# A change to a kernel

A Trainium2 kernel in raw Bass. Each change is traced through the code before it is run; then its result is given, and at the end why.

## The inputs

From the reference program:

~~~python
kernel_name = 'mk_flamingo_gated_d1_seqx_r4_f7bd2b'
_drawn_inputs = setup_inputs
def setup_inputs(seed: int=0):
    np.random.seed(seed)
    _w = jnp.asarray
    def _rec_inputs():
        import jax
        import jax.numpy as jnp
        _rk = jax.random.key(seed)
        x = 7.22e-05 + 1 * jax.random.normal(jax.random.fold_in(_rk, 1), (8, 256, 512), jnp.float32)
        _lenS = 256 - jax.random.randint(jax.random.fold_in(_rk, 7), (8,), 0, max(1, 256 // 4) + 1, jnp.int32)
        _lenS2 = 256 - jax.random.randint(jax.random.fold_in(_rk, 8), (8,), 0, max(1, 256 // 4) + 1, jnp.int32)
        _ctx_2048P = jax.random.normal(jax.random.fold_in(_rk, 11), (8, 16, 512), jnp.float32)
        _ctx_2048c = jax.random.dirichlet(jax.random.fold_in(_rk, 511), 0.3 * jnp.ones((16,), jnp.float32), (8, 256))
        _ctx_2048t = jnp.einsum('bsk,bkd->bsd', _ctx_2048c, _ctx_2048P)
        _ctx_2048t = _ctx_2048t * jax.lax.rsqrt(jnp.mean(jnp.square(_ctx_2048t)) + 1e-12) * 0.953939
        ctx_2048 = 4.13588e-05 + 0.999923 * (_ctx_2048t + 0.3 * jax.random.normal(jax.random.fold_in(_rk, 611), (8, 256, 512), jnp.float32))
        _g = jax.random.normal(jax.random.fold_in(_rk, 9001), (2, 1), jnp.float32)
        _g = jnp.sign(_g) * jnp.maximum(jnp.abs(_g), 1.0) + (_g == 0) * 1.0
        g_xattn = _g[0]
        g_ffn = _g[1]
        return (x, ctx_2048, g_xattn, g_ffn)
    x, ctx_2048, g_xattn, g_ffn = _rec_inputs()
    def _L0_xattn_setup():
        import jax, jax.numpy as jnp
        import numpy as np
        N_HEAD = 8
        key = jax.random.key(seed)
        k1, k2, k3 = jax.random.split(key, 3)
        B, D, L = (4, 256, 512)
        q = jax.random.normal(k1, (B, D, L), dtype=jnp.float32)
        k = jax.random.normal(k2, (B, D, L), dtype=jnp.float32)
        v = jax.random.normal(k3, (B, D, L), dtype=jnp.float32)
        gamma = jnp.ones((), dtype=jnp.float32)
        return {'q': q, 'k': k, 'v': v, 'gamma': gamma}
    _L0_xattn_all = _L0_xattn_setup()
    _L0_xattn_in = {k: v for k, v in _L0_xattn_all.items() if k in ('gamma',)}
    del _L0_xattn_all
    def _L0_ffn_setup():
        import jax, jax.numpy as jnp
        import numpy as np
        FP8 = jnp.float8_e4m3fn
        key = jax.random.key(seed)
        k1, k2 = jax.random.split(key)
        input1 = jax.random.normal(k1, (2, 1024, 512), dtype=jnp.float32)
        input2 = jax.random.normal(k2, (512, 512), dtype=jnp.float32)
        scale = jnp.array(0.5, dtype=jnp.float32)
        scale1 = jnp.array(0.5, dtype=jnp.float32)
        return {'input1': input1, 'input2': input2, 'scale': scale, 'scale1': scale1}
    _L0_ffn_all = _L0_ffn_setup()
    _L0_ffn_in = {k: v for k, v in _L0_ffn_all.items() if k in ('input2', 'scale', 'scale1')}
    del _L0_ffn_all
    return {'x': x, 'ctx_2048': ctx_2048, 'g_xattn': g_xattn, 'g_ffn': g_ffn, 'L0_xattn_gamma': _L0_xattn_in['gamma'], 'L0_ffn_input2': _L0_ffn_in['input2'], 'L0_ffn_scale': _L0_ffn_in['scale'], 'L0_ffn_scale1': _L0_ffn_in['scale1']}
def setup_inputs(seed=0):
    import zlib
    import numpy as np
    out = dict(_drawn_inputs(seed))
    spreads = {}
    factors = {}
    for name, (base, spread) in spreads.items():
        noise = np.random.default_rng([zlib.crc32(name.encode()), seed]).standard_normal(out[name].shape)
        drawn = base * np.exp(spread * noise) if base else spread * noise
        out[name] = jnp.asarray(drawn.astype(out[name].dtype))
    for name, factor in factors.items():
        out[name] = (out[name] * factor).astype(out[name].dtype)
    return out
~~~

## The kernel

This version passes the check below. Parts that the changes do not touch are left out, as marked.

~~~python
from contextlib import ExitStack
import concourse.bass as bass
from concourse import mybir
F32 = mybir.dt.float32
F32R = mybir.dt.float32r
BF16 = mybir.dt.bfloat16
U32 = mybir.dt.uint32
ALU = mybir.AluOpType
ACT = mybir.ActivationFunctionType
AX = mybir.AxisListType.X
P = 128
L = 512
D = 32
IMAGES, CHANNELS = 8, 256
TILES = IMAGES * CHANNELS // P
HEADS_PER_TILE = P // D
PAIR = 2
STEPS = TILES * HEADS_PER_TILE // PAIR
CHUNKS = L // P
UNITS = PAIR * CHUNKS
SLOTS = 2 * HEADS_PER_TILE
ONES_ROW = 3 * D
Q_HI, Q_LO, K_HI, K_LO = range(4)
STACKED = ((Q_HI, K_HI), (Q_LO, K_HI), (Q_HI, K_LO))
STACK_DMAS = PAIR * len(STACKED)
LN_EPS = 1e-5
SM_SCALE = float(D) ** -0.5
DMA = 16
EXPONENT_BITS = 0x7F800000
ROUND_AT = 1.5 * 2.0 ** 20
ROUND_LEAST = ROUND_AT * 2.0 ** -6
FP8_MAX = 448.0
HUGE = 3.0e38
FIRST_STEP, LOOP_FIRST, LOOPS, LAST_STEP = -6, 10, 4, STEPS + 10
BODY = 4
def upto(eng, sem, count, i, per_loop):
    if i is None:
        if count > 0:
            eng.wait_ge(sem, count)
    else:
        assert count > 0
        eng.wait_ge(sem, i * per_loop + count)
def runs(index, i, n, per_loop):
    if i is None:
        return 0 <= index < n
    assert index >= 0 and index + per_loop * (LOOPS - 1) < n
    return True
def steps(eng, step):
    for s in range(FIRST_STEP, LOOP_FIRST):
        step(s, None)
    with eng.Fori(0, LOOPS) as i:
        for s in range(LOOP_FIRST, LOOP_FIRST + BODY):
            step(s, i)
    for s in range(LOOP_FIRST + BODY * LOOPS, LAST_STEP):
        step(s, None)
def build(nc, x, ctx_in, g_xattn, g_ffn, gamma, w_in, scale_in, scale1_in, out):
# ... lines 57 to 60 left out
    def tile_of(dram, t, i):
        return dram[t, :, :] if i is None else dram[bass.ds(i * 2 + t, 1), :, :].rearrange("a p l -> (a p) l")
    es = ExitStack()
    with es:
        def sb(name, shape, dt=F32):
            return es.enter_context(nc.sbuf_tensor(name, shape, dt))
        def pb(name):
            return es.enter_context(nc.psum_tensor(name, [P, L], F32))
        def sem(name):
            return es.enter_context(nc.semaphore(name))
        stack = sb("stack", [P, 2, SLOTS, L], F32R)
        q_stack, k_stack = stack[:, 0, :, :], stack[:, 1, :, :]
        probs = sb("probs", [P, 2, HEADS_PER_TILE, CHUNKS, L])
        x_in = sb("x_in", [P, 2, L])
# ... lines 75 to 79 left out
        o_sb = sb("o_sb", [P, 2, L])
# ... lines 81 to 83 left out
        x_res = sb("x_res", [P, 2, L])
        x1 = sb("x1", [P, 2, L])
        z = sb("z", [P, 2, L])
        magic = sb("magic", [P, 2, L])
        q8 = sb("q8", [P, 2, L], BF16)
        q8_t = sb("q8_t", [P, 2, CHUNKS, P], BF16)
        y_sb = sb("y_sb", [P, 2, L])
        den_col = sb("den_col", [P, 2, L * HEADS_PER_TILE // P])
        neg_max = sb("neg_max", [P, 2, UNITS])
        max_rows = sb("max_rows", [UNITS, 2, P])
        stats = sb("stats", [P, 4, nc.vector.BN_STATS_DIM])
        moments = sb("moments", [P, 4, 2])
        rstd = sb("rstd", [P, 4, 1])
        minus_half = sb("minus_half", [P, 1])
        eps = sb("eps", [P, 1])
        biggest = sb("biggest", [P, 2, 3])
        ffn_gain = sb("ffn_gain", [P, 2, 1])
        scalars = sb("scalars", [P, 5])
        gates = sb("gates", [P, 2])
        recips = sb("recips", [P, 2])
        att_gain = sb("att_gain", [P, 1])
        ffn_scale = sb("ffn_scale", [P, 2])
# ... lines 106 to 109 left out
        ident = sb("ident", [P, P])
        ident16 = sb("ident16", [P, P], BF16)
        ones = sb("ones", [P, D])
# ... lines 113 to 116 left out
        ps_small = pb("ps_small")
# ... lines 118 to 121 left out
        res_loaded = [sem(f"res_loaded{n}") for n in range(2)]
# ... lines 123 to 127 left out
        y_sb_free = [sem(f"y_sb_free{n}") for n in range(2)]
        small_loaded = sem("small_loaded")
# ... lines 130 to 133 left out
        v_t_ready = sem("v_t_ready")
        pv_done = sem("pv_done")
        q8_t_ready = sem("q8_t_ready")
        y_ready = sem("y_ready")
        probs_ready = sem("probs_ready")
        max_rows_ready = sem("max_rows_ready")
        v_t_saved = sem("v_t_saved")
        q8_t_saved = sem("q8_t_saved")
# ... lines 142 to 145 left out
        gates_ready = sem("gates_ready")
# ... lines 147 to 149 left out
        q_normed = sem("q_normed")
        inv_ready = sem("inv_ready")
        x1_ready = sem("x1_ready")
        stats2_ready = sem("stats2_ready")
        moments2_ready = sem("moments2_ready")
        z_ready = sem("z_ready")
        exponent_ready = sem("exponent_ready")
        biggest_ready = sem("biggest_ready")
        gain_ready = sem("gain_ready")
        y_added = sem("y_added")
        weights_ready = sem("weights_ready")
        w_chain = sem("w_chain")
        ident16_ready = sem("ident16_ready")
        constants_ready = sem("constants_ready")
        ident_zeroed = sem("ident_zeroed")
        rstd_ready = sem("rstd_ready")
        rstd2_ready = sem("rstd2_ready")
        rstd2_scaled = sem("rstd2_scaled")
        k_lo_ready = sem("k_lo_ready")
        q_lo_ready = sem("q_lo_ready")
        o_normed = sem("o_normed")
        magic_ready = sem("magic_ready")
        rounded_up = sem("rounded_up")
        q8_ready = sem("q8_ready")
        var_ready = sem("var_ready")
        var2_ready = sem("var2_ready")
        block = es.enter_context(nc.Block())
        @block.sync
        def _(sp):
            for n, src in enumerate((g_xattn, g_ffn, gamma, scale_in, scale1_in)):
                sp.dma_start(scalars[:, n:n + 1], src.unsqueeze(0).to_broadcast([P, 1])).then_inc(small_loaded, DMA)
            def step(s, i):
                even, b4 = s % 2 == 0, s % BODY
                t = (s + 6) // 2
                if even and (i is None or t < TILES) and runs(t, i, TILES, 2):
                    upto(sp, q_normed, t - 1, i, 2)
                    sp.dma_start(x_in[:, t % 2, :], tile_of(x_t, t, i)).then_inc(x_loaded[t % 2], DMA)
                    upto(sp, k_hi_ready, t - 1, i, 2)
                    upto(sp, k_lo_ready, t - 1, i, 2)
                    sp.dma_start(c_in[:, t % 2, :], tile_of(c_t, t, i)).then_inc(c_loaded[t % 2], DMA)
                if s == FIRST_STEP + 2:
                    sp.dma_start(w_f[:, :, :], w_k).then_inc(w_loaded, DMA)
                if runs(s + 1, i, STEPS, BODY):
                    n = s + 1
# ... lines 194 to 234 left out
            for n in range(2):
                sp.wait_ge(y_sb_free[n], DMA * (TILES // 2 + 1))
        @block.gpsimd
        def _(pool):
            nc.gpsimd.memset(minus_half[:], -0.5).then_inc(constants_ready, 1)
            nc.gpsimd.memset(eps[:], LN_EPS).then_inc(constants_ready, 1)
            nc.gpsimd.memset(ones[:], 1.0).then_inc(constants_ready, 1)
            nc.gpsimd.memset(ident[:], 0.0).then_inc(ident_zeroed, 1)
            pool.wait_ge(ident_zeroed, 1)
            nc.gpsimd.affine_select(out=ident[:], in_=ident[:], compare_op=ALU.not_equal, fill=1.0, base=0,
                                    pattern=[[-1, P]], channel_multiplier=1).then_inc(constants_ready, 1)
            pool.wait_ge(constants_ready, 4)
            nc.gpsimd.memset(k_stack[ONES_ROW:ONES_ROW + 1, :, :].bitcast(F32), 1.0).then_inc(constants_ready, 1)
            pool.wait_ge(constants_ready, 5)
            for n in range(2):
                nc.gpsimd.memset(y_sb[:, n, 0:1], 0.0).then_inc(y_sb_free[n], DMA)
            pool.wait_ge(small_loaded, 5 * DMA)
            def inverse_deviation(eng_wait, count, i, n, var_sem, done):
                upto(pool, eng_wait, count, i, 2)
                nc.gpsimd.tensor_tensor(rstd[:, n, :], moments[:, n, 1:2], eps[:], ALU.add).then_inc(var_sem, 1)
                upto(pool, var_sem, count, i, 2)
                nc.gpsimd.tensor_tensor(rstd[:, n, :], rstd[:, n, :], minus_half[:], ALU.pow).then_inc(done, 1)
            def step(s, i):
                even = s % 2 == 0
                t = (s + 5) // 2
                if not even and runs(t, i, TILES, 2):
                    inverse_deviation(moments_ready, t + 1, i, t % 2, var_ready, rstd_ready)
                t = (s + 4) // 2
                if even and runs(t, i, TILES, 2):
                    upto(pool, k_hi_ready, t + 1, i, 2)
                    for n in (2 * t - 4, 2 * t - 3):
                        upto(pool, stacked[n % BODY], DMA * STACK_DMAS * (n // BODY + 1), i, DMA * STACK_DMAS)
                    nc.gpsimd.tensor_tensor(k_lo[:, t % 2, :], c_in[:, t % 2, :], k_hi[:, t % 2, :].bitcast(F32),
                                            ALU.subtract).then_inc(k_lo_ready, 1)
                    upto(pool, q_hi_ready, t + 1, i, 2)
                    nc.gpsimd.tensor_tensor(q_lo[:, t % 2, :], x_in[:, t % 2, :], q_hi[:, t % 2, :].bitcast(F32),
                                            ALU.subtract).then_inc(q_lo_ready, 1)
                t = (s - 6) // 2
                if even and runs(t, i, TILES, 2):
                    inverse_deviation(moments2_ready, t + 1, i, 2 + t % 2, var2_ready, rstd2_ready)
                    upto(pool, rstd2_ready, t + 1, i, 2)
                    nc.gpsimd.tensor_tensor(rstd[:, 2 + t % 2, :], rstd[:, 2 + t % 2, :], scalars[:, 3:4],
                                            ALU.mult).then_inc(rstd2_scaled, 1)
                t = (s - 7) // 2
                if not even and runs(t, i, TILES, 2):
                    m, zz = magic[:, t % 2, :], z[:, t % 2, :]
                    upto(pool, magic_ready, t + 1, i, 2)
                    nc.gpsimd.tensor_tensor(zz, zz, m, ALU.add).then_inc(rounded_up, 1)
                    upto(pool, rounded_up, t + 1, i, 2)
                    upto(pool, q8_t_ready, t - 1, i, 2)
                    upto(pool, biggest_ready, t - 1, i, 2)
                    nc.gpsimd.tensor_tensor(q8[:, t % 2, :], zz, m, ALU.subtract).then_inc(q8_ready, 1)
                t = (s - 5) // 2
                if not even and runs(t, i, TILES, 2):
                    upto(pool, o_saved, t + 1, i, 2)
                    upto(pool, inv_broadcast, DMA * (t + 1), i, 2 * DMA)
                    nc.gpsimd.tensor_tensor(o_sb[:, t % 2, :], o_sb[:, t % 2, :], inv_sb[:, t % 2, :],
                                            ALU.mult).then_inc(o_normed, 1)
            steps(pool, step)
        @block.scalar
        def _(act):
            act.wait_ge(small_loaded, 5 * DMA)
            nc.scalar.activation(gates[:], scalars[:, 0:2], ACT.Tanh).then_inc(gates_ready, 1)
            def step(s, i):
                even = s % 2 == 0
                def free_attention_banks():
                    t = (s - 4) // 2
                    if even and runs(t, i, TILES, 2):
                        upto(act, pv_done, t + 1, i, 2)
                        upto(act, x1_ready, t - 1, i, 2)
                        nc.scalar.copy(o_sb[:, t % 2, :], ps_o[:]).then_inc(o_saved, 1)
                        upto(act, den_spread, DMA * (t - 1), i, 2 * DMA)
                        nc.scalar.copy(den_sb[:, t % 2, :], ps_den[:]).then_inc(den_saved, 1)
                def save_max_rows():
                    n = s + 1
                    if runs(n, i, STEPS, BODY):
                        upto(act, max_t_ready, n + 1, i, BODY)
                        if i is not None or n >= 2:
                            upto(act, max_stacked[(n - 2) % BODY], DMA * ((n - 2) // BODY + 1), i, DMA)
                        nc.scalar.copy(max_rows[:, n % 2, :], ps_small[0:UNITS, 0:P]).then_inc(max_rows_ready, 1)
                def split_k():
                    t = (s + 4) // 2
                    if even and runs(t, i, TILES, 2):
                        upto(act, c_loaded[t % 2], DMA * (t // 2 + 1), i, DMA)
                        for n in (2 * t - 4, 2 * t - 3):
                            upto(act, stacked[n % BODY], DMA * STACK_DMAS * (n // BODY + 1), i, DMA * STACK_DMAS)
                        nc.scalar.copy(k_hi[:, t % 2, :], c_in[:, t % 2, :]).then_inc(k_hi_ready, 1)
                def split_q():
                    t = (s + 4) // 2
                    if even and runs(t, i, TILES, 2):
                        upto(act, q_normed, t + 1, i, 2)
                        nc.scalar.copy(q_hi[:, t % 2, :], x_in[:, t % 2, :]).then_inc(q_hi_ready, 1)
                def save_v():
                    t = s // 2
# ... lines 329 to 333 left out
                def save_q8():
                    t = (s - 9) // 2
                    if not even and runs(t, i, TILES, 2):
                        upto(act, q8_t_ready, t + 1, i, 2)
                        nc.scalar.copy(q8_t[:, t % 2, :, :], ps_small.ap().bitcast(BF16)[:, 0:L].rearrange(
                            "p (c r) -> p c r", c=CHUNKS)).then_inc(q8_t_saved, 1)
                def exponentials(u):
                    if runs(s, i, STEPS, BODY):
                        upto(act, st_ready, UNITS * s + u + 1, i, UNITS * BODY)
                        t = s // 2
                        if u == 0:
                            upto(act, pv_done, t - 1, i, 2)
                        nc.scalar.activation(probs[:, t % 2, PAIR * (s % 2) + u // CHUNKS, u % CHUNKS, :],
                                             ps_st[u % 2][:], ACT.Exp, scale=SM_SCALE).then_inc(probs_ready, 1)
                free_attention_banks()
                exponentials(0)
                save_max_rows()
                exponentials(1)
                split_k()
                exponentials(2)
                exponentials(3)
                split_q()
                exponentials(4)
                save_v()
                exponentials(5)
                save_q8()
                exponentials(6)
                exponentials(7)
            steps(act, step)
        @block.vector
        def _(dve):
            dve.wait_ge(constants_ready, 5)
            nc.vector.tensor_copy(ident16[:], ident[:]).then_inc(ident16_ready, 1)
            chain = [0]
            def link(ins):
                chain[0] += 1
                ins.then_inc(w_chain, 1)
                dve.wait_ge(w_chain, chain[0])
            def gains():
                dve.wait_ge(small_loaded, 5 * DMA)
                link(nc.vector.reciprocal(recips[:], scalars[:, 3:5]))
                dve.wait_ge(gates_ready, 1)
                nc.vector.tensor_scalar(att_gain[:], gates[:, 0:1], scalars[:, 2:3], None, ALU.mult)
                link(nc.vector.tensor_scalar(ffn_scale[:, 0:1], gates[:, 1:2], recips[:, 0:1], recips[:, 1:2],
                                             ALU.mult, ALU.mult))
            def round_weights(c):
                w = w_f[:, c, :]
                if c == 0:
                    dve.wait_ge(w_loaded, DMA)
                link(nc.vector.tensor_scalar(w, w, scalars[:, 4:5], None, ALU.mult))
                link(nc.vector.tensor_scalar(w_m[:].bitcast(U32), w.bitcast(U32), EXPONENT_BITS, None,
# ... lines 385 to 394 left out
            def step(s, i):
                even = s % 2 == 0
                def maximum(u):
                    n = s + 2
                    if runs(n, i, STEPS, BODY):
                        upto(dve, s_ready, UNITS * n + u + 1, i, UNITS * BODY)
                        if u == 0:
                            upto(dve, max_t_ready, n - 1, i, BODY)
                        nc.vector.tensor_reduce(neg_max[:, n % 2, u:u + 1], ps_s[u % 2][:], AX, ALU.max,
                                                negate=True).then_inc(maxed, 1)
                def measure_x():
                    t = (s + 5) // 2
                    if not even and runs(t, i, TILES, 2):
                        upto(dve, x_loaded[t % 2], DMA * (t // 2 + 1), i, DMA)
                        nc.vector.bn_stats(stats[:, t % 2, :], x_in[:, t % 2, :]).then_inc(stats_ready, 1)
                        upto(dve, stats_ready, t + 1, i, 2)
                def moments_of_x():
                    t = (s + 5) // 2
                    if not even and runs(t, i, TILES, 2):
                        nc.vector.bn_aggr(moments[:, t % 2, :], stats[:, t % 2, :]).then_inc(moments_ready, 1)
                def normalise_x():
                    t = (s + 4) // 2
                    if even and runs(t, i, TILES, 2):
                        upto(dve, rstd_ready, t + 1, i, 2)
                        nc.vector.tensor_scalar(x_in[:, t % 2, :], x_in[:, t % 2, :], moments[:, t % 2, 0:1],
                                                rstd[:, t % 2, :], ALU.subtract, ALU.mult).then_inc(q_normed, 1)
                def invert_sums():
                    t = (s - 5) // 2
                    if not even and runs(t, i, TILES, 2):
                        upto(dve, den_spread, DMA * (t + 1), i, 2 * DMA)
                        nc.vector.reciprocal(den_col[:, t % 2, :], den_col[:, t % 2, :]).then_inc(inv_ready, 1)
                def add_attention():
                    t = (s - 6) // 2
                    if even and runs(t, i, TILES, 2):
                        upto(dve, o_normed, t + 1, i, 2)
                        upto(dve, y_added, t - 1, i, 2)
                        upto(dve, res_loaded[t % 2], DMA * (t // 2 + 1), i, DMA)
                        nc.vector.scalar_tensor_tensor(out=x1[:, t % 2, :], in0=o_sb[:, t % 2, :], scalar=att_gain[:],
                                                       in1=x_res[:, t % 2, :], op0=ALU.mult,
                                                       op1=ALU.add).then_inc(x1_ready, 1)
                def measure_x1():
                    t = (s - 6) // 2
                    if even and runs(t, i, TILES, 2):
                        upto(dve, x1_ready, t + 1, i, 2)
                        nc.vector.bn_stats(stats[:, 2 + t % 2, :], x1[:, t % 2, :]).then_inc(stats2_ready, 1)
                        upto(dve, stats2_ready, t + 1, i, 2)
                def moments_of_x1():
                    t = (s - 6) // 2
                    if even and runs(t, i, TILES, 2):
                        nc.vector.bn_aggr(moments[:, 2 + t % 2, :], stats[:, 2 + t % 2, :]
                                          ).then_inc(moments2_ready, 1)
                def normalise_x1():
                    t = (s - 7) // 2
                    if not even and runs(t, i, TILES, 2):
                        upto(dve, rstd2_scaled, t + 1, i, 2)
                        nc.vector.tensor_scalar(z[:, t % 2, :], x1[:, t % 2, :], moments[:, 2 + t % 2, 0:1],
                                                rstd[:, 2 + t % 2, :], ALU.subtract, ALU.mult).then_inc(z_ready, 1)
                def powers_of_two():
                    t = (s - 7) // 2
                    if not even and runs(t, i, TILES, 2):
                        upto(dve, z_ready, t + 1, i, 2)
                        nc.vector.tensor_scalar(magic[:, t % 2, :].bitcast(U32), z[:, t % 2, :].bitcast(U32),
                                                EXPONENT_BITS, None, ALU.bitwise_and).then_inc(exponent_ready, 1)
# ... lines 458 to 463 left out
                def gain_of_rows():
                    t = (s - 9) // 2
                    if not even and runs(t, i, TILES, 2):
                        n = t % 2
                        upto(dve, q8_ready, t + 1, i, 2)
                        nc.vector.tensor_reduce(biggest[:, n, 0:1], q8[:, n, :], AX, ALU.max,
                                                apply_absolute_value=True).then_inc(biggest_ready, 1)
                        upto(dve, biggest_ready, t + 1, i, 2)
                        nc.vector.tensor_scalar(biggest[:, n, 1:2], biggest[:, n, 0:1], FP8_MAX, HUGE,
                                                ALU.is_gt, ALU.mult).then_inc(gain_ready, 1)
                        upto(dve, gain_ready, 3 * t + 1, i, 6)
                        nc.vector.tensor_scalar(biggest[:, n, 2:3], biggest[:, n, 1:2], HUGE, None,
                                                ALU.mult).then_inc(gain_ready, 1)
                        upto(dve, gain_ready, 3 * t + 2, i, 6)
                        nc.vector.scalar_tensor_tensor(out=ffn_gain[:, n, :], in0=biggest[:, n, 2:3],
                                                       scalar=biggest[:, n, 2:3], in1=ffn_scale[:, 0:1],
                                                       op0=ALU.subtract, op1=ALU.add).then_inc(gain_ready, 1)
                def add_product():
                    t = (s - 10) // 2
                    if even and runs(t, i, TILES, 2):
                        upto(dve, y_ready, t + 1, i, 2)
                        upto(dve, gain_ready, 3 * t + 3, i, 6)
                        upto(dve, y_sb_free[t % 2], DMA * (t // 2 + 1), i, DMA)
                        nc.vector.scalar_tensor_tensor(out=y_sb[:, t % 2, :], in0=ps_y[:], scalar=ffn_gain[:, t % 2, :],
                                                       in1=x1[:, t % 2, :], op0=ALU.mult,
                                                       op1=ALU.add).then_inc(y_added, 1)
                normalise_x()
                maximum(0)
                add_product()
                invert_sums()
                maximum(1)
                normalise_x1()
                maximum(2)
                add_attention()
                powers_of_two()
                maximum(3)
                measure_x1()
# ... lines 501 to 503 left out
                measure_x()
                maximum(5)
                moments_of_x()
                gain_of_rows()
                maximum(6)
                maximum(7)
                if s == 1:
                    gains()
                if s in (1, 2, 3, 5):
                    round_weights((1, 2, 3, 5).index(s))
            steps(dve, step)
        @block.tensor
        def _(pe):
            pe.wait_ge(constants_ready, 5)
            pe.wait_ge(ident16_ready, 1)
            def step(s, i):
                even = s % 2 == 0
                def scores_t(u):
                    if runs(s, i, STEPS, BODY):
                        slot, c = PAIR * (s % BODY) + u // CHUNKS, u % CHUNKS
                        if u == 0:
                            upto(pe, max_stacked[s % BODY], DMA * (s // BODY + 1), i, DMA)
                        upto(pe, probs_ready, UNITS * s + u - 1, i, UNITS * BODY)
                        nc.tensor.matmul(ps_st[u % 2][:], k_stack[0:ONES_ROW + 1, slot, c * P:(c + 1) * P],
                                         q_stack[0:ONES_ROW + 1, slot, :], start=True, stop=True
                                         ).then_inc(st_ready, 1)
# ... lines 530 to 558 left out
                def transpose_max():
                    n = s + 1
                    if runs(n, i, STEPS, BODY):
                        upto(pe, maxed, UNITS * (n + 1), i, UNITS * BODY)
                        upto(pe, max_rows_ready, n, i, BODY)
                        if even:
                            upto(pe, q8_t_saved, (s - 10) // 2 + 1, i, 2)
                        else:
                            upto(pe, v_t_saved, (s - 1) // 2 + 1, i, 2)
                        nc.tensor.transpose(ps_small[0:UNITS, 0:P], neg_max[:, n % 2, :], ident[:]
# ... lines 569 to 578 left out
                def transpose_q8():
                    t = (s - 9) // 2
                    if not even and runs(t, i, TILES, 2):
                        upto(pe, q8_ready, t + 1, i, 2)
                        upto(pe, max_rows_ready, min(s + 2, STEPS) if i is None else s + 2, i, BODY)
                        upto(pe, v_t_saved, min((s - 1) // 2 + 1, TILES) if i is None else (s - 1) // 2 + 1, i, 2)
                        upto(pe, q8_t_saved, t, i, 2)
                        for c in range(CHUNKS):
                            last = nc.tensor.transpose(ps_small.ap().bitcast(BF16)[:, c * P:(c + 1) * P],
                                                       q8[:, t % 2, c * P:(c + 1) * P], ident16[:])
                        last.then_inc(q8_t_ready, 1)
                def product():
                    t = (s - 9) // 2
                    if not even and runs(t, i, TILES, 2):
                        upto(pe, q8_t_saved, t + 1, i, 2)
                        upto(pe, y_added, t, i, 2)
                        if t == 0:
                            upto(pe, weights_ready, CHUNKS, None, 0)
                        for c in range(CHUNKS):
                            last = nc.tensor.matmul(ps_y[:], q8_t[:, t % 2, c, :], w8[:, c, :],
                                                    start=c == 0, stop=c == CHUNKS - 1)
                        last.then_inc(y_ready, 1)
                for u in range(UNITS):
                    scores_t(u)
                    scores(u)
                    if u == 0:
                        transpose_max()
                    if u % 2 == 1:
                        attend(u // 2)
                    if u == 2:
                        transpose_v()
                    if u == 3:
                        transpose_q8()
                    if u == 5:
                        product()
            steps(pe, step)
_INS = ["x", "ctx_2048", "g_xattn", "g_ffn", "L0_xattn_gamma", "L0_ffn_input2", "L0_ffn_scale", "L0_ffn_scale1"]
def kernel(**inputs):
# ... lines 617 to 622 left out
    for name in _INS:
        a = _np.ascontiguousarray(inputs[name])
        arrays[f"in_{name}"] = a
        args.append(nc.dram_tensor(f"in_{name}", a.shape, _mybir.dt.from_np(a.dtype), kind="ExternalInput").ap())
    args.append(nc.dram_tensor("out_x", (IMAGES, CHANNELS, L), F32, kind="ExternalOutput").ap())
# ... lines 628 to 631 left out
~~~

## The check

Each version is built for the chip and then run in the instruction-level simulator with its race detector on. The run must end, and the outputs must be finite and agree with the reference within bounds. A version can fail by a data race, a semaphore race, a deadlock, NaN or inf, wrong values, a read of memory that it has not written, or a refusal by the build. The simulator fills memory that was never written with NaN and refuses most reads of bytes that still belong to an earlier tile.

## Change 1, to the kernel above

~~~diff
--- before.py
+++ after.py
@@ -4,6 +4,7 @@
 F32 = mybir.dt.float32
 F32R = mybir.dt.float32r
 BF16 = mybir.dt.bfloat16
+F16 = mybir.dt.float16
 U32 = mybir.dt.uint32
 ALU = mybir.AluOpType
 ACT = mybir.ActivationFunctionType
@@ -25,12 +26,14 @@
 STACK_DMAS = PAIR * len(STACKED)
 LN_EPS = 1e-5
 SM_SCALE = float(D) ** -0.5
+CONSTANTS = 7
 DMA = 16
 EXPONENT_BITS = 0x7F800000
 ROUND_AT = 1.5 * 2.0 ** 20
 ROUND_LEAST = ROUND_AT * 2.0 ** -6
 FP8_MAX = 448.0
 HUGE = 3.0e38
+FP16_GUARD = 144.0
 FIRST_STEP, LOOP_FIRST, LOOPS, LAST_STEP = -6, 10, 4, STEPS + 10
 BODY = 4
 def upto(eng, sem, count, i, per_loop):
@@ -86,7 +89,7 @@
         z = sb("z", [P, 2, L])
         magic = sb("magic", [P, 2, L])
         q8 = sb("q8", [P, 2, L], BF16)
-        q8_t = sb("q8_t", [P, 2, CHUNKS, P], BF16)
+        q8_t = sb("q8_t", [P, 2, CHUNKS, P], F16)
         y_sb = sb("y_sb", [P, 2, L])
         den_col = sb("den_col", [P, 2, L * HEADS_PER_TILE // P])
         neg_max = sb("neg_max", [P, 2, UNITS])
@@ -94,9 +97,11 @@
         stats = sb("stats", [P, 4, nc.vector.BN_STATS_DIM])
         moments = sb("moments", [P, 4, 2])
         rstd = sb("rstd", [P, 4, 1])
+        shift = sb("shift", [P, 4, 1])
+        zero = sb("zero", [P, 1])
+        zero16 = sb("zero16", [P, 1], BF16)
         minus_half = sb("minus_half", [P, 1])
         eps = sb("eps", [P, 1])
-        biggest = sb("biggest", [P, 2, 3])
         ffn_gain = sb("ffn_gain", [P, 2, 1])
         scalars = sb("scalars", [P, 5])
         gates = sb("gates", [P, 2])
@@ -134,6 +139,7 @@
         v_t_ready = sem("v_t_ready")
         pv_done = sem("pv_done")
         q8_t_ready = sem("q8_t_ready")
+        nan_ready = sem("nan_ready")
         y_ready = sem("y_ready")
         probs_ready = sem("probs_ready")
         max_rows_ready = sem("max_rows_ready")
@@ -154,7 +160,7 @@
         moments2_ready = sem("moments2_ready")
         z_ready = sem("z_ready")
         exponent_ready = sem("exponent_ready")
-        biggest_ready = sem("biggest_ready")
+        sums_inverted = sem("sums_inverted")
         gain_ready = sem("gain_ready")
         y_added = sem("y_added")
         weights_ready = sem("weights_ready")
@@ -165,6 +171,10 @@
         rstd_ready = sem("rstd_ready")
         rstd2_ready = sem("rstd2_ready")
         rstd2_scaled = sem("rstd2_scaled")
+        shift_product = sem("shift_product")
+        shift_ready = sem("shift_ready")
+        shift2_product = sem("shift2_product")
+        shift2_ready = sem("shift2_ready")
         k_lo_ready = sem("k_lo_ready")
         q_lo_ready = sem("q_lo_ready")
         o_normed = sem("o_normed")
@@ -176,18 +186,19 @@
         block = es.enter_context(nc.Block())
         @block.sync
         def _(sp):
-            for n, src in enumerate((g_xattn, g_ffn, gamma, scale_in, scale1_in)):
-                sp.dma_start(scalars[:, n:n + 1], src.unsqueeze(0).to_broadcast([P, 1])).then_inc(small_loaded, DMA)
             def step(s, i):
                 even, b4 = s % 2 == 0, s % BODY
                 t = (s + 6) // 2
                 if even and (i is None or t < TILES) and runs(t, i, TILES, 2):
-                    upto(sp, q_normed, t - 1, i, 2)
+                    upto(sp, q_lo_ready, t - 1, i, 2)
                     sp.dma_start(x_in[:, t % 2, :], tile_of(x_t, t, i)).then_inc(x_loaded[t % 2], DMA)
                     upto(sp, k_hi_ready, t - 1, i, 2)
                     upto(sp, k_lo_ready, t - 1, i, 2)
                     sp.dma_start(c_in[:, t % 2, :], tile_of(c_t, t, i)).then_inc(c_loaded[t % 2], DMA)
-                if s == FIRST_STEP + 2:
+                if s == FIRST_STEP + 1:
+                    for n, src in enumerate((g_xattn, g_ffn, gamma, scale_in, scale1_in)):
+                        sp.dma_start(scalars[:, n:n + 1], src.unsqueeze(0).to_broadcast([P, 1])
+                                     ).then_inc(small_loaded, DMA)
                     sp.dma_start(w_f[:, :, :], w_k).then_inc(w_loaded, DMA)
                 if runs(s + 1, i, STEPS, BODY):
                     n = s + 1
@@ -237,28 +248,41 @@
         @block.gpsimd
         def _(pool):
             nc.gpsimd.memset(minus_half[:], -0.5).then_inc(constants_ready, 1)
+            nc.gpsimd.memset(zero[:], 0.0).then_inc(constants_ready, 1)
             nc.gpsimd.memset(eps[:], LN_EPS).then_inc(constants_ready, 1)
-            nc.gpsimd.memset(ones[:], 1.0).then_inc(constants_ready, 1)
-            nc.gpsimd.memset(ident[:], 0.0).then_inc(ident_zeroed, 1)
-            pool.wait_ge(ident_zeroed, 1)
-            nc.gpsimd.affine_select(out=ident[:], in_=ident[:], compare_op=ALU.not_equal, fill=1.0, base=0,
-                                    pattern=[[-1, P]], channel_multiplier=1).then_inc(constants_ready, 1)
-            pool.wait_ge(constants_ready, 4)
-            nc.gpsimd.memset(k_stack[ONES_ROW:ONES_ROW + 1, :, :].bitcast(F32), 1.0).then_inc(constants_ready, 1)
-            pool.wait_ge(constants_ready, 5)
-            for n in range(2):
-                nc.gpsimd.memset(y_sb[:, n, 0:1], 0.0).then_inc(y_sb_free[n], DMA)
-            pool.wait_ge(small_loaded, 5 * DMA)
-            def inverse_deviation(eng_wait, count, i, n, var_sem, done):
-                upto(pool, eng_wait, count, i, 2)
+            pool.wait_ge(constants_ready, 3)
+            def constants():
+                nc.gpsimd.memset(ones[:], 1.0).then_inc(constants_ready, 1)
+                nc.gpsimd.memset(zero16[:], 0.0).then_inc(constants_ready, 1)
+                nc.gpsimd.memset(ident[:], 0.0).then_inc(ident_zeroed, 1)
+                pool.wait_ge(ident_zeroed, 1)
+                nc.gpsimd.affine_select(out=ident[:], in_=ident[:], compare_op=ALU.not_equal, fill=1.0, base=0,
+                                        pattern=[[-1, P]], channel_multiplier=1).then_inc(constants_ready, 1)
+                pool.wait_ge(constants_ready, 6)
+                nc.gpsimd.memset(k_stack[ONES_ROW:ONES_ROW + 1, :, :].bitcast(F32), 1.0
+                                 ).then_inc(constants_ready, 1)
+                pool.wait_ge(constants_ready, CONSTANTS)
+                for n in range(2):
+                    nc.gpsimd.memset(y_sb[:, n, 0:1], 0.0).then_inc(y_sb_free[n], DMA)
+            def inverse_deviation(measured, count, i, n, var_sem, done):
+                upto(pool, measured, count, i, 2)
                 nc.gpsimd.tensor_tensor(rstd[:, n, :], moments[:, n, 1:2], eps[:], ALU.add).then_inc(var_sem, 1)
                 upto(pool, var_sem, count, i, 2)
                 nc.gpsimd.tensor_tensor(rstd[:, n, :], rstd[:, n, :], minus_half[:], ALU.pow).then_inc(done, 1)
+            def shift_of(scaled, count, i, n, product_sem, done):
+                upto(pool, scaled, count, i, 2)
+                nc.gpsimd.tensor_tensor(shift[:, n, :], moments[:, n, 0:1], rstd[:, n, :], ALU.mult
+                                        ).then_inc(product_sem, 1)
+                upto(pool, product_sem, count, i, 2)
+                nc.gpsimd.tensor_tensor(shift[:, n, :], zero[:], shift[:, n, :], ALU.subtract).then_inc(done, 1)
             def step(s, i):
                 even = s % 2 == 0
                 t = (s + 5) // 2
                 if not even and runs(t, i, TILES, 2):
                     inverse_deviation(moments_ready, t + 1, i, t % 2, var_ready, rstd_ready)
+                    shift_of(rstd_ready, t + 1, i, t % 2, shift_product, shift_ready)
+                if s == FIRST_STEP + 2:
+                    constants()
                 t = (s + 4) // 2
                 if even and runs(t, i, TILES, 2):
                     upto(pool, k_hi_ready, t + 1, i, 2)
@@ -271,10 +295,18 @@
                                             ALU.subtract).then_inc(q_lo_ready, 1)
                 t = (s - 6) // 2
                 if even and runs(t, i, TILES, 2):
+                    upto(pool, o_normed, t + 1, i, 2)
+                    upto(pool, y_added, t - 1, i, 2)
+                    upto(pool, res_loaded[t % 2], DMA * (t // 2 + 1), i, DMA)
+                    nc.gpsimd.tensor_tensor(x1[:, t % 2, :], o_sb[:, t % 2, :], x_res[:, t % 2, :],
+                                            ALU.add).then_inc(x1_ready, 1)
                     inverse_deviation(moments2_ready, t + 1, i, 2 + t % 2, var2_ready, rstd2_ready)
+                    if t == 0:
+                        pool.wait_ge(small_loaded, 5 * DMA)
                     upto(pool, rstd2_ready, t + 1, i, 2)
                     nc.gpsimd.tensor_tensor(rstd[:, 2 + t % 2, :], rstd[:, 2 + t % 2, :], scalars[:, 3:4],
                                             ALU.mult).then_inc(rstd2_scaled, 1)
+                    shift_of(rstd2_scaled, t + 1, i, 2 + t % 2, shift2_product, shift2_ready)
                 t = (s - 7) // 2
                 if not even and runs(t, i, TILES, 2):
                     m, zz = magic[:, t % 2, :], z[:, t % 2, :]
@@ -282,7 +314,6 @@
                     nc.gpsimd.tensor_tensor(zz, zz, m, ALU.add).then_inc(rounded_up, 1)
                     upto(pool, rounded_up, t + 1, i, 2)
                     upto(pool, q8_t_ready, t - 1, i, 2)
-                    upto(pool, biggest_ready, t - 1, i, 2)
                     nc.gpsimd.tensor_tensor(q8[:, t % 2, :], zz, m, ALU.subtract).then_inc(q8_ready, 1)
                 t = (s - 5) // 2
                 if not even and runs(t, i, TILES, 2):
@@ -293,8 +324,6 @@
             steps(pool, step)
         @block.scalar
         def _(act):
-            act.wait_ge(small_loaded, 5 * DMA)
-            nc.scalar.activation(gates[:], scalars[:, 0:2], ACT.Tanh).then_inc(gates_ready, 1)
             def step(s, i):
                 even = s % 2 == 0
                 def free_attention_banks():
@@ -319,6 +348,20 @@
                         for n in (2 * t - 4, 2 * t - 3):
                             upto(act, stacked[n % BODY], DMA * STACK_DMAS * (n // BODY + 1), i, DMA * STACK_DMAS)
                         nc.scalar.copy(k_hi[:, t % 2, :], c_in[:, t % 2, :]).then_inc(k_hi_ready, 1)
+                def normalise_x():
+                    t = (s + 4) // 2
+                    if even and runs(t, i, TILES, 2):
+                        upto(act, shift_ready, t + 1, i, 2)
+                        nc.scalar.activation(x_in[:, t % 2, :], x_in[:, t % 2, :], ACT.Identity,
+                                             scale=rstd[:, t % 2, :], bias=shift[:, t % 2, :]
+                                             ).then_inc(q_normed, 1)
+                def normalise_x1():
+                    t = (s - 7) // 2
+                    if not even and runs(t, i, TILES, 2):
+                        upto(act, shift2_ready, t + 1, i, 2)
+                        nc.scalar.activation(z[:, t % 2, :], x1[:, t % 2, :], ACT.Identity,
+                                             scale=rstd[:, 2 + t % 2, :], bias=shift[:, 2 + t % 2, :]
+                                             ).then_inc(z_ready, 1)
                 def split_q():
                     t = (s + 4) // 2
                     if even and runs(t, i, TILES, 2):
@@ -335,8 +378,8 @@
                     t = (s - 9) // 2
                     if not even and runs(t, i, TILES, 2):
                         upto(act, q8_t_ready, t + 1, i, 2)
-                        nc.scalar.copy(q8_t[:, t % 2, :, :], ps_small.ap().bitcast(BF16)[:, 0:L].rearrange(
-                            "p (c r) -> p c r", c=CHUNKS)).then_inc(q8_t_saved, 1)
+                        nc.scalar.mul(q8_t[:, t % 2, :, :], ps_small.ap().bitcast(BF16)[:, 0:L].rearrange(
+                            "p (c r) -> p c r", c=CHUNKS), FP16_GUARD).then_inc(q8_t_saved, 1)
                 def exponentials(u):
                     if runs(s, i, STEPS, BODY):
                         upto(act, st_ready, UNITS * s + u + 1, i, UNITS * BODY)
@@ -347,23 +390,26 @@
                                              ps_st[u % 2][:], ACT.Exp, scale=SM_SCALE).then_inc(probs_ready, 1)
                 free_attention_banks()
                 exponentials(0)
+                exponentials(1)
                 save_max_rows()
-                exponentials(1)
+                normalise_x()
+                normalise_x1()
+                exponentials(2)
+                split_q()
+                exponentials(3)
+                exponentials(4)
                 split_k()
-                exponentials(2)
-                exponentials(3)
-                split_q()
-                exponentials(4)
+                exponentials(5)
                 save_v()
-                exponentials(5)
+                exponentials(6)
                 save_q8()
-                exponentials(6)
                 exponentials(7)
+                if s == 0:
+                    act.wait_ge(small_loaded, 5 * DMA)
+                    nc.scalar.activation(gates[:], scalars[:, 0:2], ACT.Tanh).then_inc(gates_ready, 1)
             steps(act, step)
         @block.vector
         def _(dve):
-            dve.wait_ge(constants_ready, 5)
-            nc.vector.tensor_copy(ident16[:], ident[:]).then_inc(ident16_ready, 1)
             chain = [0]
             def link(ins):
                 chain[0] += 1
@@ -376,6 +422,8 @@
                 nc.vector.tensor_scalar(att_gain[:], gates[:, 0:1], scalars[:, 2:3], None, ALU.mult)
                 link(nc.vector.tensor_scalar(ffn_scale[:, 0:1], gates[:, 1:2], recips[:, 0:1], recips[:, 1:2],
                                              ALU.mult, ALU.mult))
+                link(nc.vector.tensor_scalar(ffn_scale[:, 0:1], ffn_scale[:, 0:1], 1.0 / FP16_GUARD, None,
+                                             ALU.mult))
             def round_weights(c):
                 w = w_f[:, c, :]
                 if c == 0:
@@ -412,26 +460,14 @@
                     t = (s + 5) // 2
                     if not even and runs(t, i, TILES, 2):
                         nc.vector.bn_aggr(moments[:, t % 2, :], stats[:, t % 2, :]).then_inc(moments_ready, 1)
-                def normalise_x():
-                    t = (s + 4) // 2
-                    if even and runs(t, i, TILES, 2):
-                        upto(dve, rstd_ready, t + 1, i, 2)
-                        nc.vector.tensor_scalar(x_in[:, t % 2, :], x_in[:, t % 2, :], moments[:, t % 2, 0:1],
-                                                rstd[:, t % 2, :], ALU.subtract, ALU.mult).then_inc(q_normed, 1)
                 def invert_sums():
                     t = (s - 5) // 2
                     if not even and runs(t, i, TILES, 2):
                         upto(dve, den_spread, DMA * (t + 1), i, 2 * DMA)
-                        nc.vector.reciprocal(den_col[:, t % 2, :], den_col[:, t % 2, :]).then_inc(inv_ready, 1)
-                def add_attention():
-                    t = (s - 6) // 2
-                    if even and runs(t, i, TILES, 2):
-                        upto(dve, o_normed, t + 1, i, 2)
-                        upto(dve, y_added, t - 1, i, 2)
-                        upto(dve, res_loaded[t % 2], DMA * (t // 2 + 1), i, DMA)
-                        nc.vector.scalar_tensor_tensor(out=x1[:, t % 2, :], in0=o_sb[:, t % 2, :], scalar=att_gain[:],
-                                                       in1=x_res[:, t % 2, :], op0=ALU.mult,
-                                                       op1=ALU.add).then_inc(x1_ready, 1)
+                        nc.vector.reciprocal(den_col[:, t % 2, :], den_col[:, t % 2, :]).then_inc(sums_inverted, 1)
+                        upto(dve, sums_inverted, t + 1, i, 2)
+                        nc.vector.tensor_scalar(den_col[:, t % 2, :], den_col[:, t % 2, :], att_gain[:], None,
+                                                ALU.mult).then_inc(inv_ready, 1)
                 def measure_x1():
                     t = (s - 6) // 2
                     if even and runs(t, i, TILES, 2):
@@ -443,12 +479,6 @@
                     if even and runs(t, i, TILES, 2):
                         nc.vector.bn_aggr(moments[:, 2 + t % 2, :], stats[:, 2 + t % 2, :]
                                           ).then_inc(moments2_ready, 1)
-                def normalise_x1():
-                    t = (s - 7) // 2
-                    if not even and runs(t, i, TILES, 2):
-                        upto(dve, rstd2_scaled, t + 1, i, 2)
-                        nc.vector.tensor_scalar(z[:, t % 2, :], x1[:, t % 2, :], moments[:, 2 + t % 2, 0:1],
-                                                rstd[:, 2 + t % 2, :], ALU.subtract, ALU.mult).then_inc(z_ready, 1)
                 def powers_of_two():
                     t = (s - 7) // 2
                     if not even and runs(t, i, TILES, 2):
@@ -464,37 +494,23 @@
                 def gain_of_rows():
                     t = (s - 9) // 2
                     if not even and runs(t, i, TILES, 2):
-                        n = t % 2
-                        upto(dve, q8_ready, t + 1, i, 2)
-                        nc.vector.tensor_reduce(biggest[:, n, 0:1], q8[:, n, :], AX, ALU.max,
-                                                apply_absolute_value=True).then_inc(biggest_ready, 1)
-                        upto(dve, biggest_ready, t + 1, i, 2)
-                        nc.vector.tensor_scalar(biggest[:, n, 1:2], biggest[:, n, 0:1], FP8_MAX, HUGE,
-                                                ALU.is_gt, ALU.mult).then_inc(gain_ready, 1)
-                        upto(dve, gain_ready, 3 * t + 1, i, 6)
-                        nc.vector.tensor_scalar(biggest[:, n, 2:3], biggest[:, n, 1:2], HUGE, None,
-                                                ALU.mult).then_inc(gain_ready, 1)
-                        upto(dve, gain_ready, 3 * t + 2, i, 6)
-                        nc.vector.scalar_tensor_tensor(out=ffn_gain[:, n, :], in0=biggest[:, n, 2:3],
-                                                       scalar=biggest[:, n, 2:3], in1=ffn_scale[:, 0:1],
-                                                       op0=ALU.subtract, op1=ALU.add).then_inc(gain_ready, 1)
+                        upto(dve, nan_ready, t + 1, i, 2)
+                        nc.vector.tensor_scalar(ffn_gain[:, t % 2, :], ps_small[:, 0:1], ffn_scale[:, 0:1], None,
+                                                ALU.add).then_inc(gain_ready, 1)
                 def add_product():
                     t = (s - 10) // 2
                     if even and runs(t, i, TILES, 2):
                         upto(dve, y_ready, t + 1, i, 2)
-                        upto(dve, gain_ready, 3 * t + 3, i, 6)
+                        upto(dve, gain_ready, t + 1, i, 2)
                         upto(dve, y_sb_free[t % 2], DMA * (t // 2 + 1), i, DMA)
                         nc.vector.scalar_tensor_tensor(out=y_sb[:, t % 2, :], in0=ps_y[:], scalar=ffn_gain[:, t % 2, :],
                                                        in1=x1[:, t % 2, :], op0=ALU.mult,
                                                        op1=ALU.add).then_inc(y_added, 1)
-                normalise_x()
                 maximum(0)
                 add_product()
                 invert_sums()
                 maximum(1)
-                normalise_x1()
                 maximum(2)
-                add_attention()
                 powers_of_two()
                 maximum(3)
                 measure_x1()
@@ -504,9 +520,12 @@
                 measure_x()
                 maximum(5)
                 moments_of_x()
-                gain_of_rows()
                 maximum(6)
                 maximum(7)
+                gain_of_rows()
+                if s == -2:
+                    dve.wait_ge(constants_ready, CONSTANTS)
+                    nc.vector.tensor_copy(ident16[:], ident[:]).then_inc(ident16_ready, 1)
                 if s == 1:
                     gains()
                 if s in (1, 2, 3, 5):
@@ -514,8 +533,7 @@
             steps(dve, step)
         @block.tensor
         def _(pe):
-            pe.wait_ge(constants_ready, 5)
-            pe.wait_ge(ident16_ready, 1)
+            pe.wait_ge(constants_ready, CONSTANTS)
             def step(s, i):
                 even = s % 2 == 0
                 def scores_t(u):
@@ -562,7 +580,7 @@
                         upto(pe, maxed, UNITS * (n + 1), i, UNITS * BODY)
                         upto(pe, max_rows_ready, n, i, BODY)
                         if even:
-                            upto(pe, q8_t_saved, (s - 10) // 2 + 1, i, 2)
+                            upto(pe, gain_ready, (s - 10) // 2 + 1, i, 2)
                         else:
                             upto(pe, v_t_saved, (s - 1) // 2 + 1, i, 2)
                         nc.tensor.transpose(ps_small[0:UNITS, 0:P], neg_max[:, n % 2, :], ident[:]
@@ -582,7 +600,9 @@
                         upto(pe, q8_ready, t + 1, i, 2)
                         upto(pe, max_rows_ready, min(s + 2, STEPS) if i is None else s + 2, i, BODY)
                         upto(pe, v_t_saved, min((s - 1) // 2 + 1, TILES) if i is None else (s - 1) // 2 + 1, i, 2)
-                        upto(pe, q8_t_saved, t, i, 2)
+                        upto(pe, gain_ready, t, i, 2)
+                        if t == 0:
+                            pe.wait_ge(ident16_ready, 1)
                         for c in range(CHUNKS):
                             last = nc.tensor.transpose(ps_small.ap().bitcast(BF16)[:, c * P:(c + 1) * P],
                                                        q8[:, t % 2, c * P:(c + 1) * P], ident16[:])
@@ -593,7 +613,11 @@
                         upto(pe, q8_t_saved, t + 1, i, 2)
                         upto(pe, y_added, t, i, 2)
                         if t == 0:
-                            upto(pe, weights_ready, CHUNKS, None, 0)
+                            pe.wait_ge(weights_ready, CHUNKS)
+                        for c in range(CHUNKS):
+                            last = nc.tensor.matmul(ps_small[:, 0:1], q8_t[:, t % 2, c, :], zero16[:],
+                                                    start=c == 0, stop=c == CHUNKS - 1)
+                        last.then_inc(nan_ready, 1)
                         for c in range(CHUNKS):
                             last = nc.tensor.matmul(ps_y[:], q8_t[:, t % 2, c, :], w8[:, c, :],
                                                     start=c == 0, stop=c == CHUNKS - 1)
@@ -601,13 +625,12 @@
                 for u in range(UNITS):
                     scores_t(u)
                     scores(u)
-                    if u == 0:
+                    if u == 1:
                         transpose_max()
                     if u % 2 == 1:
                         attend(u // 2)
-                    if u == 2:
+                    if u == 3:
                         transpose_v()
-                    if u == 3:
                         transpose_q8()
                     if u == 5:
                         product()
~~~

### Trace

**Step 1. The diff in order.**
- Names: `F16`, `CONSTANTS = 7`, `FP16_GUARD = 144.0`. `q8_t` becomes fp16; `shift`, `zero`, `zero16` arrive; `biggest` leaves. New semaphores are `nan_ready`, `sums_inverted` and four for the shifts; `biggest_ready` leaves.
- SP: the scalar loads move to step -5, beside `w_f`. The `x_in` reload waits for `q_lo_ready`.
- Pool: the constants are split, with the second half at step -4. `shift_of` follows each deviation. Pool makes `x1`; the `biggest_ready` wait leaves.
- ACT: the Tanh moves to the end of step 0. Both normalisations become Identity activations. `save_q8` multiplies by 144. The order of the `exponentials` and their neighbours changes.
- DVE: `ffn_scale` is divided by 144; `den_col` is multiplied by `att_gain`; `gain_of_rows` reads `ps_small[:, 0:1]`; the ident16 copy moves to step -2.
- PE: the waits on `ps_small` become `gain_ready`; `product` gains four matmuls with `zero16`; `transpose_max` moves to u = 1 and `transpose_v` to u = 3.

**Step 2. Constants.** Are all seven increments made before their readers? `minus_half`, `zero`, `eps` give 3; `ones`, `zero16`, the `affine_select` give 6; the `k_stack` memset gives 7. PE waits for 7 before any step, DVE at step -2. Pool at step -5 waits for `moments_ready`, which DVE makes from `x_in` with no constant needed, so step -4 is reached. `transpose_q8` waits for `ident16_ready` at t = 0. This closes.

**Step 3. The normalisation of x.** Scale `rstd` and bias `0 - mean * rstd` give (x - mean) * rstd, and `[P, 1]` pointer operands are legal on ACT. `shift_of` waits on `rstd_ready`, then on its own product, and ACT on `shift_ready`. Could SP overwrite `x_in` while it is read? Loading tile t waits for `q_lo_ready` t-1, meaning tile t-2 is done; `q_lo` itself waited for `q_hi_ready`, and that copy waited for `q_normed`. Closed by `upto(sp, q_lo_ready, t - 1, i, 2)`.

**Step 4. x1 on Pool.** All operands are in SBUF, which GpSimd may access. At s = 6, t = 0: `o_normed` 1 comes from Pool's step 5, `y_added` needs nothing, and `res_loaded` is waited. DVE's `measure_x1` waits for `x1_ready`, and Pool's second deviation then waits for `moments2_ready`. At s = 10, `y_added` 1 is tile 0, added by DVE in that same step before `measure_x1`, so there is no cycle. The gain moves to `den_col`: `invert_sums` at s = 5 reads `att_gain`, written at s = 1 and followed by two completed `link` waits. That closes too.

**Step 5. fp16 values.** q8 carries few significant bits; 448 * 144 = 64512 is below the fp16 maximum of 65504, while 480 * 144 = 69120 overflows to infinity, and infinity times zero gives the NaN that the old HUGE chain produced. For finite tiles the column is 0 and the gain is `ffn_scale / 144`, which undoes the factor. The dtype declaration of `w8` is left out, and the Trainium skill does not say whether fp16 beside bf16 is refused in a matmul; nothing is built on that.

**Step 6. `ps_small` column 0.** The new matmuls follow PE's wait for `q8_t_saved` t+1, so ACT has finished reading. DVE waits for `nan_ready`. The next writer, `transpose_max` at even s, waits for `gain_ready` (s-10)//2 + 1: at s = 10 that is 1, tile 0. After the last max transpose, `transpose_q8` waits for `gain_ready` t. No race shows on the printed lines.

**Step 7. ACT's new order against PE's.** ACT's step now runs, after `free_attention_banks()`: `exponentials(0)`, `(1)`, `save_max_rows`, both normalisations, `(2)`, `split_q`, `(3)`, `(4)`, `split_k`, `(5)`, `save_v`, `(6)`, `save_q8`, `(7)`.
- `save_max_rows` now follows `exponentials(1)`, and PE's `transpose_max` follows `scores_t(1)`: consistent.
- `save_v` follows `exponentials(5)`. `transpose_v` at u = 3 precedes it, and the printed users of `v_t_saved` come later: consistent, as far as printed.
- `save_q8` follows `exponentials(6)`. Does `product` on PE need `save_q8` before it can emit `scores_t(6)`?

`product` is called under `if u == 5:`, after `scores_t(5)`, `scores(5)` and `attend(2)`. Its first wait is `upto(pe, q8_t_saved, t + 1, i, 2)`. The loop calls `scores_t(6)` only in the next trip, u = 6.

**Step 8. The first trip with real counts: s = 9, t = (9-9)//2 = 0, i = None.** PE has issued 8 * 9 = 72 units in steps 0 to 8 and units 0 to 5 of step 9, so `st_ready` can reach at most 78. PE then stands at `q8_t_saved >= 1`.

ACT in step 9 passes `exponentials(5)`, which needs 8*9 + 5 + 1 = 78. It then meets `exponentials(6)`, which waits for 8*9 + 6 + 1 = 79. The 79th increment is that of `scores_t(6)`, behind PE's wait. The only printed increment of `q8_t_saved` is in `save_q8()`, behind ACT's wait.

Could anything escape this? `scores_t(u)` has no look-ahead: slot and chunk come from s and u themselves, and each call adds one to `st_ready`. `runs(9, None, 32, 4)` is true, so unit 6 is not skipped. TensorE's reorder window pulls weight loads forward, but the Trainium skill's TensorE page says that matmuls stay in program order; a sequencer wait blocks what follows it. ScalarE is strict FIFO. Before the change `save_q8` stood between `exponentials(5)` and `exponentials(6)`, which needed only 78, so the cycle comes from the move. It does not depend on timing.

**Step 9. Does something fail before step 9?** Tanh at the end of step 0 waits for `small_loaded`, issued at step -5, and `gains` at s = 1 waits for `gates_ready`: closed. `exponentials(6)` and `(7)` in steps 0 to 8 meet no `product`, since t would be negative. Pool's q8 for tile 0 is made at s = 7, so PE does reach `product` at s = 9. The left-out parts of `attend` and `scores` could only add waits.

**Step 10. Weighing.** The mixed matmul dtypes are an open but weak possibility of refusal. The cycle in step 8 is certain on every schedule: PE waits for `q8_t_saved` 1 while ACT waits for `st_ready` 79, each behind the other. DVE, Pool and SP then stop as well. The forecast is a hang at step 9.

Verdict before the run: it deadlocks (chance of passing: 3 in 100).

### Result

The version deadlocked.

~~~text
DeadlockException: Deadlock detected!
simulate(): machine quiescent with 11 timeline(s) still parked — deadlock:
  Core 0: ACT waits for PE, PE waits for ACT.
  The program has branches, so an instruction said to be still to come may never run.
  Core 0: ACT is stuck at I-1255 (Activation, kernel.py:389): st_ready (Sem123) is 78 and must be >= 79. PE I-3046 (Matmult, kernel.py:545) would add 1, but comes 9 instructions after I-3036, where PE is stuck; 81 more instructions would add to it.
  Core 0: PE is stuck at I-3036 (EventSemaphore, just before kernel.py:618): q8_t_saved (Sem134) is 0 and must be >= 1. ACT I-1257 (Activation, kernel.py:381) would add 1, but comes 1 instruction after I-1255, where ACT is stuck; 9 more instructions would add to it.
  Core 0: DVE is stuck at I-2037 (TensorReduce, kernel.py:451): s_ready (Sem124) is 94 and must be >= 95. PE I-3048 (Matmult, kernel.py:555) would add 1, but comes 10 instructions after I-3036, where PE is stuck; 65 more instructions would a
~~~

## Trying a fix

Step 8 found this fault: `st_ready` at 78 short of 79 is ACT's `exponentials(6)` at s = 9, and `q8_t_saved` at 0 short of 1 is PE's `product()`. A repair must put `save_q8()` back before `exponentials(6)`, leaving the rest of ACT's new order.

~~~diff
--- before.py
+++ after.py
@@ -402,6 +402,6 @@
                 exponentials(5)
                 save_v()
+                save_q8()
                 exponentials(6)
-                save_q8()
                 exponentials(7)
                 if s == 0:
~~~

`save_q8()` now needs only `q8_t_ready`, raised at u = 3, before `scores_t(5)`. ACT can then release `product()`, and PE goes on to `scores_t(6)`. No count or space changes. The first run ended before the zero matmuls, the fp16 product, `gain_of_rows` and the hardware loop, so a second fault could show there. The printed waits on `gain_ready`, `nan_ready` and `y_added` close, which leaves the mixed fp16 and bf16 operands as the main doubt. Chance of passing: 85 in 100.

The patched version passed the check.

The patched version passes, so the cycle at s = 9 is gone and no second fault shows in the later steps or the loop; it was not run on a chip. The patch cures the fault with one line moved. It gives up only the place of `save_q8()` behind `exponentials(6)`; the rest of ACT's new order stays. The try's "must" is too strong: on the printed lines, calling `product()` at u = 6, after `scores_t(6)`, would break this cycle too; that was not run.

## Why change 1 failed

Two in-order engines deadlock when each waits for an increment that stands behind the other's wait. The rule comes from the code's order and the message. In the passing kernel `save_q8()` stood ahead of `exponentials(6)`, so ACT's copy needed nothing that PE issues after `product()`.

A chip would hang too: the Trainium skill's page on debugging hangs lists unsatisfiable semaphore waits as a cause, and ScalarE is strict FIFO.

The trace in hindsight. Step 8 decided it; the counts and the engine pair match the message.

Step 1's "the waits on `ps_small` become `gain_ready`" is too broad: two `q8_t_saved` waits changed, while `max_rows_ready` and `v_t_saved` remain, and `product` still waits for `q8_t_saved`. Step 9's "could only add waits" about `attend` and `scores` was a guess about left-out lines; step 7's `save_v` also rests on them.

The open doubt of steps 5 and 10 about fp16 beside bf16 is settled for this check: the failing version was already built and simulated up to step 9, and the patched version ran the matmuls with values within the bounds. Step 10's stops of Pool and SP are likely, not shown in the printed message.

The trace passed over one reordering: `split_q()` now precedes `split_k()`, which holds ACT's `stacked` waits. The race detector found nothing there in the patched version; what orders it is likely in left-out lines.

To carry over. When work is reordered inside a software-pipelined step across in-order engines, list for each wait how many units the other engine has issued at its matching point, and check that no increment the other engine is blocked on sits behind a wait for a unit that it issues only later. Such a cycle can also run through more than two engines.
